# A change to a kernel

A Trainium2 kernel in Tile for eight cores. Each change is traced through the code before it is run; then its result is given, and at the end why.

## The inputs

From the reference program:

~~~python
kernel_name = 'mk_conv_seq_d2_conv_nchw128_4f1c5e'
~~~

The reference program's inputs, by name, type and shape, before any split over the cores:

~~~text
x: bfloat16 [4, 128, 64, 64]
L0_conv_norm_w: bfloat16 [128]
L0_conv_norm_b: bfloat16 [128]
L0_conv_qkv_w: bfloat16 [384, 128]
L0_conv_qkv_b: bfloat16 [384]
L0_conv_proj_w: bfloat16 [128, 128]
L0_conv_proj_b: bfloat16 [128]
L1_conv_w1: bfloat16 [128, 128, 3, 3]
L1_conv_g1: bfloat16 [128]
L1_conv_b1: bfloat16 [128]
L1_conv_w_off: bfloat16 [18, 128, 3, 3]
L1_conv_b_off: bfloat16 [18]
L1_conv_w2: bfloat16 [128, 128, 3, 3]
L1_conv_g2: bfloat16 [128]
L1_conv_b2: bfloat16 [128]
~~~

## The kernel

This version passes the check below.

~~~python
import numpy as np
import ml_dtypes
import concourse.bass as bass
import concourse.tile as tile
from concourse import mybir
from concourse.libnrt import get_dma_mask_from_physical
from concourse.replica_groups import CoreAddress, logical_to_physical_core_id
BF = mybir.dt.bfloat16
F32 = mybir.dt.float32
ACT = mybir.ActivationFunctionType
ALU = mybir.AluOpType
AX = mybir.AxisListType
ET = mybir.EngineType
GROUPS = [list(range(8))]
NARMS = 512
EARLY = 5
SCHEDULE = """
hx00 hy00 PT9:V PT3:V PT4:V hx01 hy01 hy11 hp00 PT12:V PT2:V hp01 G0e:SS PT11:V G0b:SVSS PT7:V PT5:S PT13:V
G0d:SVSS PT6:V PT0:V G0c:VSSS PT1:V PT14:V G0a:SSVV hx11 PT15:V PT10:V s3_2:S s7_2:S s1_1:V s0_1:S s3_0:V
s3_1:S s2_0:S s2_1:V s0_2:S s2_2:S s0_0:V s7_1:S s1_2:V s1_0:S s6_1:V s4_0:S hy10 hp11 hx10 c0_0 s5_0:V s5_2:S
s4_1:V s6_0:S s6_2:S c0_1 hp10 s4_2:S G1c:SVSV s7_0:S s5_1:S c0_2 G1b:SVSV G1e:SV PT8:V G1d:SVSS c1_0 G1a:SVVS
c1_1 c1_2 s10_1:S s13_2:V s14_2:S s8_0:V s11_2:S s9_1:S s8_1:V s9_2:S s10_2:S s11_1:V s9_0:S s15_1:V s10_0:S
s11_0:V s8_2:S s15_0:S s15_2:S s14_1:V s13_1:S s13_0:V s14_0:V fa s12_0:S s12_1:V c2_0 c2_1 s12_2:S c2_2 c3_4
c3_3
"""
def input_shard_spec():
    return {"x": (("core_a", "core_b"), None, None, None)}
def _consts():
    ident = np.eye(128, dtype=np.float32)
    E = np.zeros((128, 176), np.float32)
    E8 = np.zeros((128, 176), np.float32)
    sel = np.zeros((128, 4, 128), np.float32)
    for t in range(4):
        for m in range(32):
            if m < 25:
                E[32 * t + m, 60 + (m // 5) * 14 + m % 5] = 1.0
            k = 7 * t + m - 25
            if m >= 25 and k < 25:
                E8[32 * t + m, 60 + (k // 5) * 14 + k % 5] = 1.0
            for j in range(2):
                for ax in range(2):
                    if m < 25:
                        tap, shift = 4 * j + t, m
                    elif j == 0 and k < 25:
                        tap, shift = 8, k
                    else:
                        tap, shift = None, None
                    for ch in range(4):
                        if tap is None:
                            sel[32 * ch + 18, 2 * j + ax, 32 * t + m] = 5.0
                        else:
                            sel[32 * ch + 9 * ax + tap, 2 * j + ax, 32 * t + m] = 1.0
                            sel[32 * ch + 18, 2 * j + ax, 32 * t + m] = -((shift // 5 if ax == 0 else shift % 5) - 2)
    odd = (np.arange(128) // 32 % 2)[:, None, None]
    sel = np.concatenate([sel * (1 - odd), sel * odd], axis=1)
    cb = np.concatenate([ident, E, E8, sel.reshape(128, 1024)], axis=1).astype(ml_dtypes.bfloat16)
    grp = np.zeros((128, 128), np.float32)
    for g in range(32):
        grp[4 * g:4 * g + 4, 4 * g:4 * g + 4] = 0.25
    one18 = np.zeros((128, 2), np.float32)
    one18[18::32, 0] = 1.0
    pick = np.zeros((128, 3), np.float32)
    pick[0:16:2, 0] = -0.125
    pick[1:16:2, 1] = 0.125
    pick[0:16:2, 2] = 0.125
    cf = np.concatenate([grp * 0.75, one18, ident, pick], axis=1).astype(np.float32)
    pos = np.zeros((2, 32, 2048), np.float32)
    n = np.arange(2048)
    for hh in range(2):
        pos[hh, 18] = 1.0
        pos[hh, 19] = 32 * hh + n // 64
        pos[hh, 20] = n % 64
    seld = np.zeros((32, 18, 128), np.float32)
    p = np.arange(128)
    for t in range(9):
        for ax in range(2):
            seld[9 * ax + t, 2 * t + ax] = 1.0
            seld[19 + ax, 2 * t + ax] = 1.0
            seld[18, 2 * t + ax] = (t % 3 - 1 - p % 64) if ax else (t // 3 - 1 - p // 64)
    mask = np.zeros((2, 128, 2), np.float32)
    mask[1, :, 0] = 1.0
    mask[0, :, 1] = 1.0
    return cb, cf, mask, pos, seld
def kernel(tc, ins, outs):
    nc = tc.nc
    out = outs[0]
    x = ins["x"]
    V, S, T, G = nc.vector, nc.scalar, nc.tensor, nc.gpsimd
    cb_np, cf_np, mask_np, pos_np, seld_np = _consts()
    cb_d = nc.inline_tensor(cb_np, name="constb")
    cf_d = nc.inline_tensor(cf_np, name="constf")
    mk_d = nc.inline_tensor(mask_np, name="constm")
    pos_d = nc.inline_tensor(pos_np, name="constp")
    seld_d = nc.inline_tensor(seld_np, name="consts")
    from contextlib import ExitStack
    es = ExitStack()
    with es:
        P1 = es.enter_context(tc.sbuf_pool(name="persist", bufs=1))
        st_pool = es.enter_context(tc.sbuf_pool(name="small", bufs=1))
        ats = ExitStack()
        AT = ats.enter_context(tc.sbuf_pool(name="attn", bufs=1))
        x2 = x.rearrange("b c h w -> (b c) (h w)")
        mh = P1.tile([128, 1], F32, name="mh")
        V.memset(mh[:], -0.5)
        warm = P1.tile([128, 1], F32, name="warm")
        S.activation(warm[:], mh[:], ACT.Exp)
        xs = AT.tile([128, 4096], BF, name="xs")
        for i in range(4):
            nc.sync.dma_start(out=xs[:, i * 1024:(i + 1) * 1024], in_=x2[:, i * 1024:(i + 1) * 1024])
        cb = P1.tile([128, 1504], BF, name="cb")
        nc.scalar.dma_start(out=cb[:, 0:128], in_=cb_d[:, 0:128])
        wqkv = P1.tile([128, 3, 128], BF, name="wqkv")
        nc.scalar.dma_start(out=wqkv[:], in_=ins["L0_conv_qkv_w"].rearrange("(t d) c -> d t c", t=3))
        cf = P1.tile([128, 261], F32, name="cf")
        nc.scalar.dma_start(out=cf[:], in_=cf_d[:, :])
        wp = P1.tile([128, 128], BF, name="wp")
        nc.scalar.dma_start(out=wp[:], in_=ins["L0_conv_proj_w"][:, :])
        vec = P1.tile([128, 10], BF, name="vec")
        vnames = ["L0_conv_norm_w", "L0_conv_norm_b", None, None, None, "L0_conv_proj_b",
                  "L1_conv_g1", "L1_conv_b1", "L1_conv_g2", "L1_conv_b2"]
        nc.gpsimd.dma_start(out=vec[:, 0:1], in_=ins["L0_conv_norm_w"].rearrange("(c o) -> c o", o=1))
        nc.gpsimd.dma_start(out=vec[:, 1:2], in_=ins["L0_conv_norm_b"].rearrange("(c o) -> c o", o=1))
        nc.gpsimd.dma_start(out=vec[:, 2:5], in_=ins["L0_conv_qkv_b"].rearrange("(t d) -> d t", t=3))
        pid = nc.partition_id()
        h = pid % 2
        partner = nc.s_assert_within(pid + 1 - 2 * h, 0, 7)
        xq = AT.tile([128, 2048], BF, name="xq")
        nc.sync.dma_start(out=xq[:], in_=x2[:, bass.ds(h * 2048, 2048)])
        w1n = AT.tile([128, 128, 9], BF, name="w1n")
        nc.sync.dma_start(out=w1n[:], in_=ins["L1_conv_w1"].rearrange("o c a b -> o c (a b)"))
        w2n = AT.tile([128, 128, 9], BF, name="w2n")
        nc.sync.dma_start(out=w2n[:], in_=ins["L1_conv_w2"].rearrange("o c a b -> o c (a b)"))
        won = AT.tile([18, 128, 9], BF, name="won")
        nc.sync.dma_start(out=won[:], in_=ins["L1_conv_w_off"].rearrange("o c a b -> o c (a b)"))
        nc.sync.dma_start(out=cb[:, 128:1504], in_=cb_d[:, 128:1504])
        for i, n in enumerate(vnames):
            if n and i >= 5:
                nc.sync.dma_start(out=vec[:, i:i + 1], in_=ins[n].rearrange("(c o) -> c o", o=1))
        mk = P1.tile([128, 2], F32, name="mk")
        nc.sync.dma_start(out=mk[:], in_=mk_d[bass.ds(h, 1), :, :].rearrange("o p f -> (o p) f"))
        boff = P1.tile([128, 1], BF, name="boff")
        G.memset(boff[:], 0.0)
        for i in range(4):
            nc.sync.dma_start(out=boff[32 * i:32 * i + 18, :], in_=ins["L1_conv_b_off"].rearrange("(c o) -> c o", o=1))
        ident = cb[:, 0:128]
        Em = cb[:, 128:304]
        Em8 = cb[:, 304:480]
        sel = cb[:, 480:1504].rearrange("p (g j m) -> p g j m", g=2, j=4)
        grp = cf[:, 0:128]
        idf = cf[:, 130:258]
        pick = cf[0:16, 258:261]
        def smalls(n, f=1, dt=F32, p=128):
            return st_pool.tile([p, f], dt, name=n)
        xT = AT.tile([128, 32, 130], BF, name="xT")
        G.memset(xT[:, :, 128:130], 1.0)
        one = P1.tile([128, 1], F32, name="one")
        G.memset(one[:], 1.0)
        yp = P1.tile([128, 34, 66], BF, name="yp")
        G.memset(yp[:], 0.0)
        o1 = P1.tile([128, 38, 70], BF, name="o1")
        G.memset(o1[:], 0.0)
        w1T = P1.tile([128, 9, 128], BF, name="w1T")
        w2T = P1.tile([128, 9, 128], BF, name="w2T")
        woT = P1.tile([128, 9, 32], BF, name="woT")
        G.memset(woT[:], 0.0)
        qq = AT.tile([128, 2048], BF, name="qq")
        Wf = P1.tile([128, 128], BF, name="Wf")
        fb = P1.tile([128, 1], F32, name="fb")
        EPS = 1e-5
        ybnd = P1.tile([128, 2, 64], BF, name="ybnd")
        yrcv = P1.tile([128, 8, 2, 64], BF, name="yrcv")
        z1 = AT.tile([128, 32, 64], BF, name="z1")
        pay = AT.tile([128, 384], BF, name="pay")
        rcv = AT.tile([128, 8, 384], BF, name="rcv")
        hal = AT.tile([128, 2, 192], BF, name="hal")
        bn1 = smalls("bn1", 30)
        def dummies(n, pool, name):
            pd = pool.tile([128, 512], F32, name=name)
            for _ in range(n):
                T.matmul(pd[:], ident, xs[:, 0:512], start=True, stop=True)
        def bn_moments(tag, bns, st=None):
            mv = smalls(tag + "mv", 2)
            if st is None:
                st = smalls(tag + "st", 3)
            V.bn_aggr(mv[:], bns[:])
            V.tensor_scalar(mv[:, 1:2], mv[:, 1:2], EPS, None, ALU.add)
            V.tensor_copy(st[:, 0:1], mv[:, 0:1])
            V.tensor_scalar(st[:, 2:3], mv[:, 0:1], -0.125, None, ALU.mult)
            V.scalar_tensor_tensor(st[:, 1:2], mv[:, 0:1], mv[:, 0:1], mv[:, 1:2], ALU.mult, ALU.add)
            alls = st_pool.tile([128, 8, st.shape[1]], F32, name=tag + "all")
            return st, alls
        def bn_affine(tag, alls, gcol, bcol):
            sm = smalls(tag + "sm", alls.shape[2])
            V.tensor_reduce(sm[:], alls[:].rearrange("p r f -> p f r"), axis=AX.X, op=ALU.add)
            nm = sm[:, 2:3]
            nv = smalls(tag + "nv")
            V.scalar_tensor_tensor(nv[:], sm[:, 0:1], nm, sm[:, 1:2], ALU.mult, ALU.add)
            rr = smalls(tag + "rr")
            G.tensor_tensor(rr[:], nv[:], mh[:], ALU.pow)
            aa = smalls(tag + "aa")
            V.tensor_tensor(aa[:], rr[:], vecf[:, gcol:gcol + 1], ALU.mult)
            bb = smalls(tag + "bb")
            V.scalar_tensor_tensor(bb[:], nm, aa[:], vecf[:, bcol:bcol + 1], ALU.mult, ALU.add)
            return aa, bb, sm
        with tc.psum_pool(name="ps", bufs=4) as psS, tc.psum_pool(name="pacc", bufs=2) as psA, \
                tc.sbuf_pool(name="pT", bufs=4) as pTp, tc.sbuf_pool(name="ox", bufs=2) as oxp, \
                tc.manual_schedule(engines={ET.PE, ET.Activation, ET.DVE}):
            vecf = P1.tile([128, 10], F32, name="vecf")
            def tokens(g):
                pt = psS.tile([128, 8, 128], BF, name="ps")
                for i in range(8):
                    kt = g * 8 + i
                    T.transpose(pt[:, i, :], xs[:, kt * 128:(kt + 1) * 128], ident)
                return lambda eng: eng(xT[:, g * 8:(g + 1) * 8, 0:128], pt[:])
            def conv_weights(k):
                wn, wT, m = ((w1n, w1T, 128), (w2n, w2T, 128), (won, woT, 18))[k // 3]
                t0 = 3 * (k % 3)
                pt = psS.tile([128, 3, 128], BF, name="ps")
                for t in range(3):
                    T.transpose(pt[:, t, 0:m], wn[:, :, t0 + t], ident[0:m, 0:m])
                return lambda eng: eng(wT[:, t0:t0 + 3, 0:m], pt[:, :, 0:m])
            bn = smalls("bn", 36)
            sums = smalls("sums", 4)
            junk = AT.tile([128, 512], BF, name="junk")
            dv, av = 0, 0
            for i in range(8):
                sl = xs[:, i * 512:(i + 1) * 512]
                if i in (1, 3):
                    S.activation(junk[:], sl, ACT.Copy, accum_out=sums[:, av:av + 1])
                    S.activation(junk[:], sl, ACT.Square, accum_out=sums[:, 2 + av:3 + av])
                    av += 1
                else:
                    V.bn_stats(bn[:, dv * 6:(dv + 1) * 6], sl)
                    dv += 1
            ev = tokens(0)
            setup = psA.tile([128, 2, 512], F32, name="acc")
            pA = setup[:, 0, :].rearrange("p (a b) -> p a b", a=4)
            gp = setup[:, 1, :]
            T.matmul(pA[:, 0, :], wqkv[:, 0, :], wqkv[:, 1, :], start=True, stop=True)
            pw = psS.tile([128, 128], BF, name="ps")
            T.transpose(pw[:], wp[:], ident)
            ev1 = tokens(1)
            ev(S.copy)
            At = smalls("At", 128, BF)
            S.mul(At[:], pA[:, 0, :], -1.0)
            wpT = smalls("wpT", 128, BF)
            S.copy(wpT[:], pw[:])
            T.matmul(pA[:, 1, :], wqkv[:, 2, :], wpT[:], start=True, stop=True)
            Wpv = smalls("Wpv", 128, BF)
            S.mul(Wpv[:], pA[:, 1, :], -1.0)
            ev1(S.copy)
            ev2 = tokens(2)
            dummies(2, psS, "ps")
            mv = smalls("mv", 2)
            s3 = smalls("s3", 2)
            V.tensor_reduce(s3[:], sums[:].rearrange("p (a b) -> p a b", a=2), axis=AX.X, op=ALU.add)
            V.bn_aggr(mv[:], bn[:])
            ms = smalls("ms", 3)
            V.tensor_scalar(s3[:], s3[:], 1.0 / 3072.0, None, ALU.mult)
            V.tensor_scalar(s3[:, 1:2], s3[:, 1:2], EPS / 0.75, None, ALU.add)
            V.tensor_tensor(ms[:, 0:1], mv[:, 0:1], s3[:, 0:1], ALU.add)
            V.tensor_tensor(s3[:, 1:2], mv[:, 1:2], s3[:, 1:2], ALU.add)
            V.scalar_tensor_tensor(ms[:, 1:2], mv[:, 0:1], mv[:, 0:1], s3[:, 1:2], ALU.mult, ALU.add)
            V.tensor_scalar(ms[:, 2:3], ms[:, 0:1], -1.0, None, ALU.mult)
            T.matmul(gp[:, 0:3], grp, ms[:], start=True, stop=True)
            gs = smalls("gs", 3)
            V.tensor_copy(gs[:], gp[:, 0:3])
            nv = smalls("nv")
            V.scalar_tensor_tensor(nv[:], gs[:, 0:1], gs[:, 2:3], gs[:, 1:2], ALU.mult, ALU.add)
            rs = smalls("rs")
            G.tensor_tensor(rs[:], nv[:], mh[:], ALU.pow)
            V.tensor_copy(vecf[:, 0:5], vec[:, 0:5])
            a0 = smalls("a0")
            V.tensor_tensor(a0[:], rs[:], vecf[:, 0:1], ALU.mult)
            Ata = smalls("Ata", 128, BF)
            V.tensor_scalar(Ata[:], pA[:, 0, :], a0[:], None, ALU.mult)
            nb0 = smalls("nb0", 1, BF)
            V.scalar_tensor_tensor(nb0[:], gs[:, 0:1], a0[:], vecf[:, 1:2], ALU.mult, ALU.subtract)
            a0s = smalls("a0s")
            V.tensor_scalar(a0s[:], a0[:], 128.0 ** -0.5, None, ALU.mult)
            for k in range(5):
                conv_weights(k)(S.copy)
            def queries(i):
                pQ = psS.tile([128, 512], F32, name="ps")
                T.matmul(pQ[:], Ata[:], xq[:, i * 512:(i + 1) * 512], start=True, stop=True)
                return lambda: V.tensor_scalar(qq[:, i * 512:(i + 1) * 512], pQ[:], a0s[:], qb[:], ALU.mult, ALU.add)
            q0 = queries(0)
            T.matmul(gp[:, 3:4], At[:], nb0[:], start=True, stop=False)
            T.matmul(gp[:, 3:4], wqkv[:, 1, :], vec[:, 2:3], start=False, stop=True)
            dummies(5, psS, "ps")
            qb = smalls("qb")
            V.tensor_scalar(qb[:], gp[:, 3:4], a0s[:], None, ALU.mult)
            q0()
            ev2(V.tensor_copy)
            ORDER = (0, 3, 2, 1)
            pTs, accs, post = {}, {}, {}
            def s_step(i):
                kt, q0 = i % 32, ORDER[i // 32] * 512
                ps = psS.tile([128, 512], F32, name="ps")
                T.matmul(ps[:], xs[:, kt * 128:(kt + 1) * 128], qq[:, q0:q0 + 512], start=True, stop=True)
                pT = pTp.tile([128, 512], BF, name="pT")
                S.activation(pT[:], ps[:], ACT.Exp)
                pTs[i] = pT
            def av_step(i):
                kt, n = i % 32, i // 32
                if kt == 0:
                    accs[n] = psA.tile([128, 2, 512], F32, name="acc")
                for qt in range(4):
                    T.matmul(accs[n][:, qt // 2, (qt % 2) * 129:(qt % 2) * 129 + 129],
                             pTs[i][:, qt * 128:(qt + 1) * 128], xT[:, kt, 0:129],
                             start=(kt == 0 and qt % 2 == 0), stop=(kt == 31), skip_group_check=True)
            rcs = smalls("rcs", 16)
            def normalise(n):
                acc = accs[n]
                rc = rcs[:, 4 * n:4 * n + 4]
                ox = oxp.tile([128, 4, 128], BF, name="ox")
                for qt in range(4):
                    c0 = (qt % 2) * 129
                    V.reciprocal(rc[:, qt:qt + 1], acc[:, qt // 2, c0 + 128:c0 + 129])
                for qt in range(4):
                    c0 = (qt % 2) * 129
                    if n == 3 and qt % 2:
                        S.activation(ox[:, qt, :], acc[:, qt // 2, c0:c0 + 128], ACT.Copy, scale=rc[:, qt:qt + 1])
                    else:
                        V.tensor_scalar(ox[:, qt, :], acc[:, qt // 2, c0:c0 + 128], rc[:, qt:qt + 1], None, ALU.mult)
                post[n] = ox
            def untoken(n):
                po = psS.tile([128, 512], BF, name="ps")
                for qt in range(4):
                    T.transpose(po[:, qt * 128:(qt + 1) * 128], post[n][:, qt, :], ident)
                oxT = oxp.tile([128, 512], BF, name="oxT")
                V.tensor_copy(oxT[:], po[:])
                post[n] = oxT
            def project(n):
                qi = ORDER[n]
                pj = psS.tile([128, 512], F32, name="ps")
                T.matmul(pj[:], Wf[:], post[n][:], start=True, stop=True)
                yv = yp[:, 1 + 8 * qi:9 + 8 * qi, 1:65]
                V.scalar_tensor_tensor(yv, pj[:].rearrange("p (r c) -> p r c", c=64), fb[:],
                                       xq[:, qi * 512:(qi + 1) * 512].rearrange("p (r c) -> p r c", c=64), ALU.add, ALU.add)
            def weights_f():
                V.tensor_scalar(Wf[:], pA[:, 1, :], a0[:], None, ALU.mult)
                V.tensor_copy(vecf[:, 5:10], vec[:, 5:10])
                for g in (6, 8):
                    V.tensor_scalar(vecf[:, g:g + 1], vecf[:, g:g + 1], 8.0 ** 0.5, None, ALU.mult)
                T.matmul(gp[:, 4:5], Wpv[:], nb0[:], start=True, stop=False)
                T.matmul(gp[:, 4:5], wpT[:], vec[:, 4:5], start=False, stop=True)
                V.tensor_tensor(fb[:], gp[:, 4:5], vecf[:, 5:6], ALU.add)
            s_step(0)
            s_step(1)
            weights_f()
            for i in range(2, 130):
                if i < 128:
                    s_step(i)
                av_step(i - 2)
                if i == 8:
                    tokens(3)(V.tensor_copy)
                if i in (12, 15, 18):
                    queries({12: 3, 15: 2, 18: 1}[i])()
                if i in (45, 48, 51, 54):
                    conv_weights((i - 45) // 3 + 5)(V.tensor_copy)
                n = (i - 33) // 32
                if n >= 0 and n < 4:
                    k = (i - 33) % 32
                    if k == 0:
                        normalise(n)
                    if n < 3 and k == 5:
                        untoken(n)
                    if n < 3 and k == 8:
                        project(n)
                    if n == 1 and k == 9:
                        V.tensor_copy(ybnd[:, 0, :], yp[:, 1, 1:65])
                        V.tensor_copy(ybnd[:, 1, :], yp[:, 32, 1:65])
                        with tc.collective(replica_groups=GROUPS, shared_outs=[yrcv[:]], sems=1) as cc:
                            inc = cc.remote_dma_broadcast_einops(
                                yrcv[:].rearrange("p r a b -> p r (a b)"), ybnd[:].rearrange("p a b -> p (a b)"),
                                remote_sem=cc.sems[0], repeat="R p f -> S p R f")
                            cc.wait_inc(cc.sems[0], inc, acquire=[yrcv[:]])
                    if n == 2 and k == 20:
                        for (r, e, m) in ((0, 1, 0), (33, 0, 1)):
                            V.tensor_scalar(yp[:, r, 1:65], yrcv[:, bass.ds(partner, 1), e, :].rearrange("p o f -> p (o f)"),
                                            mk[:, m:m + 1], None, ALU.mult)
                        bofff = P1.tile([128, 1], F32, name="bofff")
                        V.tensor_tensor(bofff[:], boff[:], cf[:, 128:129], ALU.add)
            pzs = {(3, None): psA.tile([128, 2, 512], F32, name="acc")}
            def conv1_taps(ch, dxs, first, last, half=None):
                key = (ch, half)
                if first and ch != 3:
                    pzs[key] = psA.tile([128, 2, 512], F32, name="acc") if ch == 0 else psS.tile([128, 512], F32, name="ps")
                nr = 8 if half is None else 4
                row = 8 * ch + (4 if half else 0)
                pz = pzs[key][:, 0, :] if ch in (0, 3) else pzs[key][:, 0:64 * nr]
                for dx in dxs:
                    for dy in range(3):
                        T.matmul(pz, w1T[:, 3 * dx + dy, :], yp[:, row + dx:row + dx + nr, dy:dy + 64],
                                 start=(first and dx == dxs[0] and dy == 0), stop=(last and dx == dxs[-1] and dy == 2))
                if last:
                    n = {3: 0, 0: 1, 2: 2, 1: 3}[ch] + (1 if half else 0)
                    V.bn_stats(bn1[:, n * 6:(n + 1) * 6], pz)
                    S.copy(z1[:, row:row + nr, :], pz.rearrange("p (r c) -> p r c", c=64))
            conv1_taps(3, (0, 1, 2), True, True)
            untoken(3)
            conv1_taps(0, (0, 1), True, False)
            project(3)
            conv1_taps(2, (1, 2), True, False)
            conv1_taps(0, (2,), False, True)
            V.tensor_copy(pay[:, 0:192], z1[:, 0:3, :].rearrange("p a b -> p (a b)"))
            V.tensor_copy(pay[:, 192:384], z1[:, 29:32, :].rearrange("p a b -> p (a b)"))
            conv1_taps(2, (0,), False, True)
            conv1_taps(1, (0, 1, 2), True, True, 0)
            conv1_taps(1, (0, 1, 2), True, True, 1)
            row1, all1 = bn_moments("n1", bn1)
            with tc.collective(replica_groups=GROUPS, shared_outs=[rcv[:], all1[:]], sems=2) as cc:
                inc2 = cc.remote_dma_broadcast_einops(rcv[:], pay[:], remote_sem=cc.sems[1], repeat="R p f -> S p R f")
                inc = cc.remote_dma_broadcast_einops(all1[:], row1[:], remote_sem=cc.sems[0], repeat="R p f -> S p R f")
                cc.wait_inc(cc.sems[0], inc, acquire=[all1[:]])
                cc.wait_inc(cc.sems[1], inc2, acquire=[rcv[:]])
            dummies(6, psS, "ps")
            a1, b1, _ = bn_affine("n1", all1, 6, 7)
            dummies(10, psS, "ps")
            G.tensor_copy(hal[:, 0], rcv[:, bass.ds(partner, 1), 192:384].rearrange("p o f -> p (o f)"))
            G.tensor_copy(hal[:, 1], rcv[:, bass.ds(partner, 1), 0:192].rearrange("p o f -> p (o f)"))
            o1p = P1.tile([128, 8, 38, 14], BF, name="o1p")
            def panels(r0, r1):
                w = o1[:, r0:r1, 0:14]
                src = bass.AP(w.tensor, w.offset, [w.ap[0], [8, 8], [70, r1 - r0], [1, 14]])
                V.tensor_copy(o1p[:, :, r0:r1, :], src)
            NA = 12
            S.activation(o1[:, 3:3 + NA, 3:67], z1[:, 0:NA, :], ACT.Relu, bias=b1[:], scale=a1[:])
            ht = AT.tile([128, 2, 192], BF, name="ht")
            zt = AT.tile([128, 32 - NA, 64], BF, name="zt")
            V.tensor_scalar(zt[:], z1[:, NA:32, :], a1[:], b1[:], ALU.mult, ALU.add)
            V.tensor_scalar(o1[:, 3 + NA:35, 3:67], zt[:], 0.0, None, ALU.max)
            V.tensor_scalar(ht[:], hal[:], a1[:], b1[:], ALU.mult, ALU.add)
            for (r, e) in ((0, 0), (35, 1)):
                V.tensor_scalar(o1[:, r:r + 3, 3:67], ht[:, e, :].rearrange("p (a b) -> p a b", b=64),
                                0.0, mk[:, e:e + 1], ALU.max, ALU.mult)
            panels(0, 14)
            panels(14, 38)
        ats.close()
        AG = es.enter_context(tc.sbuf_pool(name="agp", bufs=1))
        ag = AG.tile([128, 8, 2, 1024], BF, name="ag")
        cvs = ExitStack()
        CV = cvs.enter_context(tc.sbuf_pool(name="cv", bufs=1))
        off = P1.tile([128, 512], BF, name="off")
        PT = CV.tile([112, 128, 128], BF, name="PT")
        wgt = CV.tile([128, 2, 2048], BF, name="wgt")
        Gs = CV.tile([112, 2, 9, 2, 8, 64], BF, name="Gs")
        smp = CV.tile([128, 16, 9, 2, 64], BF, name="smp")
        z2s = CV.tile([128, 2048], F32, name="z2s")
        bn2 = smalls("bn2", 30)
        fin = P1.tile([128, 2, 1024], BF, name="fin")
        engines = []
        def evac(dst, src):
            (V.tensor_copy if engines.pop(0) == "V" else S.copy)(dst, src)
        with tc.psum_pool(name="bk", bufs=7) as bk, tc.psum_pool(name="bk2", bufs=1) as bk2, tc.sbuf_pool(name="hat", bufs=2) as hp, \
                tc.manual_schedule(engines={ET.PE, ET.Activation, ET.DVE}):
            den = smalls("den", 32)
            G.tensor_scalar(den[:, 0:16], rcs[:], 1e25, None, ALU.is_le)
            G.tensor_scalar(den[:, 16:32], rcs[:], 1e-30, None, ALU.is_ge)
            okc = smalls("okc", 2)
            okf = smalls("okf", 1)
            def flags():
                V.tensor_reduce(okc[:, 0:1], lim[:, 0], axis=AX.X, op=ALU.min)
                V.tensor_reduce(okc[:, 1:2], den[:], axis=AX.X, op=ALU.min)
                V.tensor_tensor(okf[:], okc[:, 0:1], okc[:, 1:2], ALU.mult)
                V.tensor_scalar(row2[:, 3:4], okf[:], -1.0, 1.0, ALU.mult, ALU.add)
            row2 = smalls("row2", 4)
            def patches(R):
                pt = bk.tile([112, 8, 128], BF, name="bk")
                for i in range(8):
                    T.transpose(pt[:, i, :], o1p[:, i, 2 * R:2 * R + 8, :].rearrange("p r c -> p (r c)"), ident)
                evac(PT[:, 8 * R:8 * R + 8, :], pt[:])
            hb = {}
            def hat_abs(H, j, ax):
                hb[H, j, ax] = hp.tile([128, 1024], BF, name="hb%d" % ax)
                phs = []
                for _ in range(2):
                    phs.append(bk.tile([128, 512], F32, name="bk"))
                for c in (0, 2, 1, 3):
                    k = slice(64 * (c // 2), 64 * (c // 2) + 64)
                    T.matmul(phs[c // 2][:, (c % 2) * 256:(c % 2) * 256 + 256], sel[k, c % 2, 2 * j + ax, :],
                             off[k, 256 * H:256 * H + 256], start=True, stop=True)
                for i in range(2):
                    S.activation(hb[H, j, ax][:, i * 512:(i + 1) * 512], phs[i][:], ACT.Abs)
            def hat_prod(H, j):
                for ax in range(2):
                    V.tensor_scalar(hb[H, j, ax][:], hb[H, j, ax][:], 1.0, -1.0, ALU.min, ALU.add)
                V.tensor_tensor(wgt[:, j, 1024 * H:1024 * H + 1024], hb[H, j, 0][:], hb[H, j, 1][:], ALU.mult)
            def weights(H, taps, avals):
                pgs = {(t, a): bk.tile([112, 8, 64], F32, name="bk") for a in avals for t in taps}
                for b in range(8):
                    for (t, a), pg in pgs.items():
                        tl = t % 4
                        sh = (a + t // 3) * 14 + b + t % 3
                        rows = slice(0, 128) if t == 8 else slice(32 * tl, 32 * tl + 32)
                        em = Em8 if t == 8 else Em
                        wv = wgt[rows, 0 if t == 8 else t // 4, :].rearrange("p (R a C b) -> p a b R C", a=2, b=8, C=8)
                        T.matmul(pg[:, b, :], em[rows, 60 - sh:60 - sh + 112], wv[:, a, b, 8 * H:8 * H + 8],
                                 start=True, stop=True)
                for (t, a), pg in pgs.items():
                    evac(Gs[:, H, t, a], pg[:])
            def sample(R, c0, nb):
                H = R // 8
                pb = bk.tile([128, 512], F32, name="bk")
                for i in range(nb):
                    blk = R * 8 + c0 + i
                    T.matmul(pb[:, i * 144:(i + 1) * 144], PT[:, blk, :], Gs[:, H, :, :, :, blk - 64 * H],
                             start=True, stop=True)
                evac(smp[:, R, :, :, 8 * c0:8 * (c0 + nb)].rearrange("p t a (i b) -> p (t a) i b", b=8),
                     pb[:, 0:nb * 144].rearrange("p (i ta b) -> p ta i b", i=nb, b=8))
            pzs = {}
            def conv2(ch, t0, t1, half=None):
                key = (ch, half)
                if t0 == 0:
                    pzs[key] = bk.tile([128, 512], F32, name="bk") if ch == 3 else bk2.tile([128, 512], F32, name="bk2")
                nr = 4 if half is None else 2
                r0 = 4 * ch + (2 if half else 0)
                pz = pzs[key][:, 0:128 * nr]
                for t in range(t0, t1):
                    T.matmul(pz.rearrange("p (R f) -> p R f", R=nr), w2T[:, t, :],
                             smp[:, r0:r0 + nr, t].rearrange("p R a c -> p R (a c)"), start=(t == 0), stop=(t == 8))
                if t1 == 9:
                    n = ch + (1 if half else 0)
                    V.bn_stats(bn2[:, n * 6:(n + 1) * 6], pz)
                    S.copy(z2s[:, r0 * 128:(r0 + nr) * 128], pz)
            T4, T8 = (0, 1, 2, 3), (4, 5, 6, 7)
            def step(u):
                u, engs = (u + ":").split(":")[:2]
                engines.extend(engs)
                k, v = u[0], u[1:]
                if k == "P":
                    patches(int(v[1:]))
                elif k == "s":
                    R, c = v.split("_")
                    sample(int(R), 3 * int(c), (3, 3, 2)[int(c)])
                elif k == "h":
                    if v[0] == "p":
                        hat_prod(int(v[1]), int(v[2]))
                    else:
                        hat_abs(int(v[1]), int(v[2]), "xy".index(v[0]))
                elif k == "G":
                    taps, av = {"a": (T4, (0,)), "b": (T4, (1,)), "c": (T8, (0,)), "d": (T8, (1,)), "e": ((8,), (0, 1))}[v[1]]
                    weights(int(v[0]), taps, av)
                elif k == "c":
                    ch, p = int(v[0]), int(v[2])
                    if p < 3:
                        conv2(ch, 3 * p, 3 * p + 3)
                    else:
                        conv2(ch, 0, 9, p - 3)
                elif k == "w":
                    T.matmul(bk.tile([128, 512], F32, name="bk")[:], ident, cb[:, 128:640], start=True, stop=True)
                elif u == "fa":
                    flags()
                else:
                    raise ValueError(u)
                assert not engines
            units = SCHEDULE.split()
            for H in range(2):
                pz = bk.tile([128, 512], F32, name="bk")
                for i in range(9):
                    for c in range(4):
                        dx, dy = ((1, 2, 0) if (H, c) == (0, 0) else (1, 0, 2))[i // 3], i % 3
                        r0 = 2 + 16 * H + 4 * c + dx
                        T.matmul(pz[32 * c:32 * c + 32, 0:256], woT[:, 3 * dx + dy, :], o1[:, r0:r0 + 4, 2 + dy:66 + dy],
                                 start=(i == 0), stop=(i == 8))
                    if H and i == EARLY:
                        step(units.pop(0))
                        step(units.pop(0))
                if H:
                    V.tensor_scalar(off[:, 256:512], pz[:, 0:256], bofff[:], None, ALU.add)
                else:
                    S.activation(off[:, 0:256], pz[:, 0:256], ACT.Identity, bias=bofff[:])
            lim = CV.tile([128, 2, 512], BF, name="lim")
            G.tensor_scalar(lim[:, 0], off[:], 2.0, None, ALU.is_le)
            G.tensor_scalar(lim[:, 1], off[:], -2.0, None, ALU.is_ge)
            G.tensor_tensor(lim[:, 0], lim[:, 0], lim[:, 1], ALU.mult)
            for u in units:
                step(u)
        with tc.psum_pool(name="pst2", bufs=1) as pst, tc.manual_schedule(engines={ET.Activation, ET.DVE}):
            row2, all2 = bn_moments("n2", bn2, row2)
            with tc.collective(replica_groups=GROUPS, shared_outs=[all2[:]], sems=1) as cc:
                inc = cc.remote_dma_broadcast_einops(all2[:], row2[:], remote_sem=cc.sems[0], repeat="R p f -> S p R f")
                cc.wait_inc(cc.sems[0], inc, acquire=[all2[:]])
            a2, b2, sm2 = bn_affine("n2", all2, 8, 9)
            def yc(ch):
                return yp[:, 1 + 8 * ch:9 + 8 * ch, 1:65]
            def zc(ch):
                return z2s[:, ch * 512:(ch + 1) * 512]
            def fc(ch):
                return fin[:, ch // 2, (ch % 2) * 512:(ch % 2) * 512 + 512]
            def rows(ap):
                return ap.rearrange("p (r c) -> p r c", c=64)
            V.scalar_tensor_tensor(rows(zc(0)), rows(zc(0)), a2[:], yc(0), ALU.mult, ALU.add)
            V.tensor_scalar(fc(0), zc(0), b2[:], 0.0, ALU.add, ALU.max)
            for ch in (1, 2, 3):
                S.activation(fc(ch), zc(ch), ACT.Identity, bias=b2[:], scale=a2[:])
                V.tensor_tensor(rows(fc(ch)), rows(fc(ch)), yc(ch), ALU.add)
                V.tensor_scalar(fc(ch), fc(ch), 0.0, None, ALU.max)
            pfl = pst.tile([128, 512], F32, name="pst")
            T.matmul(pfl[0:1, 0:1], sm2[:, 3:4], one[:], start=True, stop=True)
            badi = smalls("badi", 1, mybir.dt.int32, 1)
            V.tensor_copy(badi[:], pfl[0:1, 0:1])
        cvs.close()
        ow = out.rearrange("b c (h r) w -> b h c (r w)", h=2)
        ov = out.rearrange("b c (h q r) w -> b h q c (r w)", h=2, q=2)
        o4 = out.rearrange("b c (h q r) w -> b h q c (r w)", h=2, q=4)
        with tc.collective(replica_groups=GROUPS, shared_outs=[ag[:]], sems=14) as cc:
            for arm in tc.SwitchCoreId([ET.Pool, ET.SP, ET.Activation], n=NARMS):
                r = arm.logical % 8
                first = arm.logical - r
                cores = {k: logical_to_physical_core_id(first + k, arm.pa.node_id) for k in range(8)}
                root = CoreAddress.from_physical(cores[0])
                masks = {k: get_dma_mask_from_physical(cores[k], cores[0]) for k in range(1, 8)}
                if r:
                    for q in range(2):
                        cc.remote_dma(ag[:, r, q], fin[:, q], remote_sem=cc.sems[2 * r - 2 + q], pid=root.pnc,
                                      routing_id=root.rid, dma_engine_mask=masks[r])
                else:
                    for p in range(4):
                        (nc.scalar if p in (0, 3) else nc.sync).dma_start(
                            out=o4[0, 0, p], in_=fin[:, p // 2, (p % 2) * 512:(p % 2) * 512 + 512])
                    cc.wait_entry_barrier(synchronizes=[])
                    for q in range(2):
                        for k in range(1, 8):
                            cc.wait_inc(cc.sems[2 * k - 2 + q], bin(masks[k]).count("1"), acquire=[ag[:, k, q]])
                    for q in range(2):
                        for k in range(1, 8):
                            (nc.sync if bin(masks[k]).count("1") == 16 else nc.scalar).dma_start(
                                out=ov[k // 2, k % 2, q], in_=ag[:, k, q])
        bad = nc.values_load(badi[0:1, 0:1], min_val=0, max_val=65535,
                             skip_runtime_bounds_check_because="a count of flagged rows, used only in a comparison")
        with tc.If(bad > 0, preferred_fallthrough_block=False):
            sl = ExitStack()
            SB = sl.enter_context(tc.sbuf_pool(name="slow", bufs=1))
            W2 = sl.enter_context(tc.sbuf_pool(name="slow2", bufs=2))
            PS = sl.enter_context(tc.psum_pool(name="slowps", bufs=2))
            PA = sl.enter_context(tc.psum_pool(name="slowacc", bufs=2))
            def gather(src):
                with tc.collective(replica_groups=GROUPS, stream="exact", shared_outs=[ag[:]], sems=1) as cc:
                    inc = cc.remote_dma_broadcast_einops(agf, src, remote_sem=cc.sems[0], repeat="R p f -> S p R f")
                    cc.wait_inc(cc.sems[0], inc, acquire=[ag[:]])
            agf = ag[:].rearrange("p r q f -> p r (q f)")
            img = SB.tile([128, 66, 66], BF, name="img")
            win = SB.tile([128, 34, 66], BF, name="win")
            V.memset(img[:], 0.0)
            even = nc.s_assert_within(pid - h, 0, 6)
            def image(half):
                return agf[:, bass.ds(even + half, 1), :].rearrange("p o (r c) -> p (o r) c", c=64)
            xf = SB.tile([128, 4096], BF, name="xf")
            nc.sync.dma_start(out=xf[:], in_=x2[:, :])
            xo = SB.tile([128, 2048], BF, name="xo")
            nc.sync.dma_start(out=xo[:], in_=x2[:, bass.ds(h * 2048, 2048)])
            xt = SB.tile([128, 32, 130], BF, name="xt")
            V.memset(xt[:, :, 128:130], 1.0)
            for kt in range(32):
                pt = PS.tile([128, 128], BF, name="s")
                T.transpose(pt[:], xf[:, kt * 128:(kt + 1) * 128], ident)
                V.tensor_copy(xt[:, kt, 0:128], pt[:])
            qs = SB.tile([128, 2048], BF, name="qs")
            for i in range(4):
                pQ = PS.tile([128, 512], F32, name="s")
                T.matmul(pQ[:], Ata[:], xo[:, i * 512:(i + 1) * 512], start=True, stop=True)
                V.tensor_scalar(qs[:, i * 512:(i + 1) * 512], pQ[:], a0s[:], qb[:], ALU.mult, ALU.add)
            yl = SB.tile([128, 2048], BF, name="yl")
            with tc.For_i(0, 2048, 128) as q0:
                qt = SB.tile([128, 128], BF, name="qt")
                V.tensor_copy(qt[:], qs[:, bass.ds(q0, 128)])
                mx = SB.tile([128, 8], F32, name="mx")
                for kc in range(8):
                    ps = PS.tile([128, 512], F32, name="s")
                    T.matmul(ps[:], qt[:], xf[:, kc * 512:(kc + 1) * 512], start=True, stop=True)
                    V.tensor_reduce(mx[:, kc:kc + 1], ps[:], axis=AX.X, op=ALU.max)
                nm = SB.tile([128, 1], F32, name="nm")
                V.tensor_reduce(nm[:], mx[:], axis=AX.X, op=ALU.max)
                V.tensor_scalar(nm[:], nm[:], -1.0, None, ALU.mult)
                acc = PA.tile([128, 512], F32, name="a")
                for kc in range(8):
                    ps = PS.tile([128, 512], F32, name="s")
                    T.matmul(ps[:], qt[:], xf[:, kc * 512:(kc + 1) * 512], start=True, stop=True)
                    pe = W2.tile([128, 512], BF, name="pe")
                    S.activation(pe[:], ps[:], ACT.Exp, bias=nm[:])
                    for i in range(4):
                        pt = PS.tile([128, 128], BF, name="s")
                        T.transpose(pt[:], pe[:, i * 128:(i + 1) * 128], ident)
                        pT = W2.tile([128, 128], BF, name="pTs")
                        V.tensor_copy(pT[:], pt[:])
                        kt = 4 * kc + i
                        T.matmul(acc[:, 0:129], pT[:], xt[:, kt, 0:129], start=(kt == 0), stop=(kt == 31))
                rc = SB.tile([128, 1], F32, name="rcs")
                V.reciprocal(rc[:], acc[:, 128:129])
                ox = SB.tile([128, 128], BF, name="oxs")
                V.tensor_scalar(ox[:], acc[:, 0:128], rc[:], None, ALU.mult)
                pt = PS.tile([128, 128], BF, name="s")
                T.transpose(pt[:], ox[:], ident)
                oxT = SB.tile([128, 128], BF, name="oxTs")
                V.tensor_copy(oxT[:], pt[:])
                pj = PS.tile([128, 128], F32, name="s")
                T.matmul(pj[:], Wf[:], oxT[:], start=True, stop=True)
                V.scalar_tensor_tensor(yl[:, bass.ds(q0, 128)], pj[:], fb[:], xo[:, bass.ds(q0, 128)], ALU.add, ALU.add)
            def window():
                V.tensor_copy(win[:], img[:, bass.ds(h * 32, 34), :])
            gather(yl[:])
            for half in range(2):
                V.tensor_copy(img[:, 1 + 32 * half:33 + 32 * half, 1:65], image(half))
            window()
            def stats(tag, zs, gcol, bcol):
                bns = SB.tile([128, 24], F32, name=tag + "bns")
                for ch in range(4):
                    V.bn_stats(bns[:, ch * 6:(ch + 1) * 6], zs[:, ch * 512:(ch + 1) * 512])
                row, allr = bn_moments(tag, bns)
                with tc.collective(replica_groups=GROUPS, stream="exact", shared_outs=[allr[:]], sems=1) as cc:
                    inc = cc.remote_dma_broadcast_einops(allr[:], row[:], remote_sem=cc.sems[0], repeat="R p f -> S p R f")
                    cc.wait_inc(cc.sems[0], inc, acquire=[allr[:]])
                return bn_affine(tag, allr, gcol, bcol)[:2]
            zs = SB.tile([128, 2048], F32, name="zs")
            zb = SB.tile([128, 2048], BF, name="zb")
            for ch in range(4):
                pz = PS.tile([128, 512], F32, name="s")
                for t in range(9):
                    T.matmul(pz[:], w1T[:, t, :], win[:, 8 * ch + t // 3:8 * ch + t // 3 + 8, t % 3:t % 3 + 64],
                             start=(t == 0), stop=(t == 8))
                V.tensor_copy(zs[:, ch * 512:(ch + 1) * 512], pz[:])
            a1s, b1s = stats("s1", zs, 6, 7)
            V.tensor_copy(zb[:], zs[:])
            gather(zb[:])
            for half in range(2):
                S.activation(img[:, 1 + 32 * half:33 + 32 * half, 1:65], image(half), ACT.Relu, bias=b1s[:], scale=a1s[:])
            window()
            oT = SB.tile([128, 32, 128], BF, name="oT")
            flat = xf
            V.tensor_copy(flat[:].rearrange("p (r c) -> p r c", c=64), img[:, 1:65, 1:65])
            for kt in range(32):
                pt = PS.tile([128, 128], BF, name="s")
                T.transpose(pt[:], flat[:, kt * 128:(kt + 1) * 128], ident)
                V.tensor_copy(oT[:, kt, :], pt[:])
            rhs = SB.tile([32, 2048], F32, name="rhs")
            nc.sync.dma_start(out=rhs[:], in_=pos_d[bass.ds(h, 1), :, :].rearrange("o p f -> (o p) f"))
            for ch in range(4):
                pz = PS.tile([128, 512], F32, name="s")
                for t in range(9):
                    T.matmul(pz[0:32, :], woT[:, t, :], win[:, 8 * ch + t // 3:8 * ch + t // 3 + 8, t % 3:t % 3 + 64],
                             start=(t == 0), stop=(t == 8))
                V.tensor_scalar(rhs[0:18, ch * 512:(ch + 1) * 512], pz[0:18, :], bofff[0:18, :], None, ALU.add)
            sd = SB.tile([32, 18, 128], F32, name="sd")
            nc.sync.dma_start(out=sd[:], in_=seld_d[:, :, :])
            sm = SB.tile([128, 9 * 2048], BF, name="sm")
            with tc.For_i(0, 9, 1) as t:
                sx = SB.tile([32, 2, 128], F32, name="sx")
                V.tensor_copy(sx[:], sd[:, bass.ds(2 * t, 2), :])
                for ch in range(4):
                    cs = slice(ch * 512, (ch + 1) * 512)
                    pu = PS.tile([128, 512], F32, name="s")
                    T.matmul(pu[:], sx[:, 0, :], rhs[:, cs], start=True, stop=True)
                    ux = SB.tile([128, 512], F32, name="ux")
                    V.tensor_copy(ux[:], pu[:])
                    pu = PS.tile([128, 512], F32, name="s")
                    T.matmul(pu[:], sx[:, 1, :], rhs[:, cs], start=True, stop=True)
                    hy = SB.tile([128, 512], F32, name="hy")
                    S.activation(hy[:], pu[:], ACT.Abs)
                    V.tensor_scalar(hy[:], hy[:], 1.0, -1.0, ALU.min, ALU.add)
                    acc = PA.tile([128, 512], F32, name="a")
                    for kt in range(32):
                        hx = W2.tile([128, 512], F32, name="hx")
                        V.tensor_scalar(hx[:], ux[:], -2.0 * kt, None, ALU.add)
                        S.activation(hx[:], hx[:], ACT.Abs)
                        V.tensor_scalar(hx[:], hx[:], 1.0, -1.0, ALU.min, ALU.add)
                        wt = W2.tile([128, 512], BF, name="wt")
                        V.tensor_tensor(wt[:], hx[:], hy[:], ALU.mult)
                        T.matmul(acc[:], oT[:, kt, :], wt[:], start=(kt == 0), stop=(kt == 31))
                    V.tensor_copy(sm[:, bass.ds(t * 2048 + ch * 512, 512)], acc[:])
            for ch in range(4):
                pz = PS.tile([128, 512], F32, name="s")
                for t in range(9):
                    T.matmul(pz[:], w2T[:, t, :], sm[:, t * 2048 + ch * 512:t * 2048 + ch * 512 + 512],
                             start=(t == 0), stop=(t == 8))
                V.tensor_copy(zs[:, ch * 512:(ch + 1) * 512], pz[:])
            a2s, b2s = stats("s2", zs, 8, 9)
            V.scalar_tensor_tensor(zs[:], zs[:], a2s[:], yl[:], ALU.mult, ALU.add)
            S.activation(zb[:], zs[:], ACT.Relu, bias=b2s[:])
            gather(zb[:])
            for r in range(8):
                nc.sync.dma_start(out=ow[r // 2, r % 2], in_=agf[:, r, :])
            sl.close()
~~~

## The check

Each version is built for the chip and then run in the instruction-level simulator with its race detector on. The run must end, and the outputs must be finite and agree with the reference within bounds. A version can fail by a data race, a semaphore race, a deadlock, NaN or inf, wrong values, a read of memory that it has not written, or a refusal by the build. The simulator fills memory that was never written with NaN and refuses most reads of bytes that still belong to an earlier tile. Tile gives a tile its slot at its first write; tiles of one tag take their slots in the order in which the code first writes them, while other ready work may be reordered; a deadlock over slots is found when the kernel is built. The race detector takes semaphore waits and drains, with what follows from them, as order. Queue order serves between TensorE's matmuls and transposes, except in the row-tile case below; on another engine it does not order a compute instruction's write after an earlier compute instruction's read, whatever the distance. It also counts as data races, when nothing orders them, two engines on one PSUM bank and 32-partition quadrant, reads included; two matmuls from different row tiles of one tiling mode into one bank and quadrant; and two Pool instructions in which different Q7 cores both read or both write the same 16 partitions, the cores being counted from each operand's start partition. A wait on an engine's compute instruction covers its earlier compute instructions. Most reads of SBUF or PSUM bytes last written under another tensor's name are refused, padding included.

## Change 1, to the kernel above

~~~diff
--- before.py
+++ after.py
@@ -15,13 +15,13 @@
 NARMS = 512
 EARLY = 5
 SCHEDULE = """
-hx00 hy00 PT9:V PT3:V PT4:V hx01 hy01 hy11 hp00 PT12:V PT2:V hp01 G0e:SS PT11:V G0b:SVSS PT7:V PT5:S PT13:V
-G0d:SVSS PT6:V PT0:V G0c:VSSS PT1:V PT14:V G0a:SSVV hx11 PT15:V PT10:V s3_2:S s7_2:S s1_1:V s0_1:S s3_0:V
-s3_1:S s2_0:S s2_1:V s0_2:S s2_2:S s0_0:V s7_1:S s1_2:V s1_0:S s6_1:V s4_0:S hy10 hp11 hx10 c0_0 s5_0:V s5_2:S
-s4_1:V s6_0:S s6_2:S c0_1 hp10 s4_2:S G1c:SVSV s7_0:S s5_1:S c0_2 G1b:SVSV G1e:SV PT8:V G1d:SVSS c1_0 G1a:SVVS
-c1_1 c1_2 s10_1:S s13_2:V s14_2:S s8_0:V s11_2:S s9_1:S s8_1:V s9_2:S s10_2:S s11_1:V s9_0:S s15_1:V s10_0:S
-s11_0:V s8_2:S s15_0:S s15_2:S s14_1:V s13_1:S s13_0:V s14_0:V fa s12_0:S s12_1:V c2_0 c2_1 s12_2:S c2_2 c3_4
-c3_3
+hx00 hy00 PT1:V hy01 hy10 hp00 PT9:V PT10:V PT0:V hx01 hx11 PT5:V PT3:V hp01 hy11 G0e:SS G0a:VSVS PT4:V PT13:S
+PT8:V G0d:SVSS PT2:V PT6:V G0c:SVSS PT7:V PT15:V G0b:VSSV hx10 PT12:V PT14:V s0_0:S s0_2:V s3_0:S s3_1:S
+s1_0:V s3_2:S s4_2:S s1_2:V s4_0:V s0_1:S s1_1:S s2_0:V s7_2:S s7_1:V s2_1:S s2_2:S s6_1:S s5_1:S hp11 s6_0:S
+s4_1:V s5_2:S PT11:V s7_0:S s5_0:S hp10 c0_0 G1d:SVSS c0_1 G1c:SVSS c0_2 s6_2:V G1e:SV G1b:SVSV c1_0 G1a:SVSV
+c1_1 c1_2 s15_2:S s13_1:V s13_2:S s11_1:S s8_1:V s14_1:S s9_1:V s12_0:S s9_2:V s10_2:S s11_2:V s10_0:S s15_1:V
+s10_1:S s14_2:V s11_0:S s15_0:S s14_0:V s9_0:S s8_0:S s12_1:S s12_2:S s13_0:V s8_2:V c3_4 c2_0 c2_1 c2_2 c3_3
+fa
 """
 def input_shard_spec():
     return {"x": (("core_a", "core_b"), None, None, None)}
@@ -420,11 +420,11 @@
             dummies(10, psS, "ps")
             G.tensor_copy(hal[:, 0], rcv[:, bass.ds(partner, 1), 192:384].rearrange("p o f -> p (o f)"))
             G.tensor_copy(hal[:, 1], rcv[:, bass.ds(partner, 1), 0:192].rearrange("p o f -> p (o f)"))
-            o1p = P1.tile([128, 8, 38, 14], BF, name="o1p")
-            def panels(r0, r1):
-                w = o1[:, r0:r1, 0:14]
-                src = bass.AP(w.tensor, w.offset, [w.ap[0], [8, 8], [70, r1 - r0], [1, 14]])
-                V.tensor_copy(o1p[:, :, r0:r1, :], src)
+            o1p = P1.tile([128, 2, 8, 22, 14], BF, name="o1p")
+            def panels(H):
+                w = o1[:, 16 * H:16 * H + 22, 0:14]
+                src = bass.AP(w.tensor, w.offset, [w.ap[0], [8, 8], [70, 22], [1, 14]])
+                V.tensor_copy(o1p[:, H], src)
             NA = 12
             S.activation(o1[:, 3:3 + NA, 3:67], z1[:, 0:NA, :], ACT.Relu, bias=b1[:], scale=a1[:])
             ht = AT.tile([128, 2, 192], BF, name="ht")
@@ -435,14 +435,16 @@
             for (r, e) in ((0, 0), (35, 1)):
                 V.tensor_scalar(o1[:, r:r + 3, 3:67], ht[:, e, :].rearrange("p (a b) -> p a b", b=64),
                                 0.0, mk[:, e:e + 1], ALU.max, ALU.mult)
-            panels(0, 14)
-            panels(14, 38)
+            panels(0)
+            panels(1)
         ats.close()
         AG = es.enter_context(tc.sbuf_pool(name="agp", bufs=1))
         ag = AG.tile([128, 8, 2, 1024], BF, name="ag")
         cvs = ExitStack()
         CV = cvs.enter_context(tc.sbuf_pool(name="cv", bufs=1))
         off = P1.tile([128, 512], BF, name="off")
+        oT = ag[:].rearrange("p r q f -> p (r q f)")[:, 0:5120].rearrange("p (h t c) -> p h t c", h=2, c=128)
+        oD = tc.dram_tile([2, 2560, 128], BF, name="oD")
         PT = CV.tile([112, 128, 128], BF, name="PT")
         wgt = CV.tile([128, 2, 2048], BF, name="wgt")
         Gs = CV.tile([112, 2, 9, 2, 8, 64], BF, name="Gs")
@@ -466,11 +468,20 @@
                 V.tensor_tensor(okf[:], okc[:, 0:1], okc[:, 1:2], ALU.mult)
                 V.tensor_scalar(row2[:, 3:4], okf[:], -1.0, 1.0, ALU.mult, ALU.add)
             row2 = smalls("row2", 4)
-            def patches(R):
-                pt = bk.tile([112, 8, 128], BF, name="bk")
-                for i in range(8):
-                    T.transpose(pt[:, i, :], o1p[:, i, 2 * R:2 * R + 8, :].rearrange("p r c -> p (r c)"), ident)
-                evac(PT[:, 8 * R:8 * R + 8, :], pt[:])
+            def positions(H, t0, t1, eng):
+                pt = bk.tile([128, 8, 128], BF, name="bk")
+                f = o1p[:, H].rearrange("p a b c -> p (a b c)")
+                for t in range(t0, t1):
+                    n = min(128, 2464 - 128 * t)
+                    T.transpose(pt[0:n, t - t0, :], f[:, 128 * t:128 * t + n], ident)
+                n = 32 if t1 == 20 else 128
+                eng(oT[:, H, t0:t1, :], pt[:, 0:t1 - t0, :])
+            def patches(H):
+                nc.sync.dma_start(out=oD[H].rearrange("(t p) c -> p t c", p=128), in_=oT[:, H])
+                for r in range(8):
+                    src = oD[H, 28 * r:28 * r + 112, :]
+                    ap = bass.AP(src.tensor, src.offset, [[128, 112], [22 * 14 * 128, 8], [1, 128]])
+                    nc.sync.dma_start(out=PT[:, 64 * H + 8 * r:64 * H + 8 * r + 8, :], in_=ap)
             hb = {}
             def hat_abs(H, j, ax):
                 hb[H, j, ax] = hp.tile([128, 1024], BF, name="hb%d" % ax)
@@ -530,7 +541,7 @@
                 engines.extend(engs)
                 k, v = u[0], u[1:]
                 if k == "P":
-                    patches(int(v[1:]))
+                    engines.clear()
                 elif k == "s":
                     R, c = v.split("_")
                     sample(int(R), 3 * int(c), (3, 3, 2)[int(c)])
@@ -569,6 +580,10 @@
                         step(units.pop(0))
                 if H:
                     V.tensor_scalar(off[:, 256:512], pz[:, 0:256], bofff[:], None, ALU.add)
+                    for k in range(2):
+                        for t in (0, 8, 16):
+                            positions(k, t, min(t + 8, 20), V.tensor_copy)
+                        patches(k)
                 else:
                     S.activation(off[:, 0:256], pz[:, 0:256], ACT.Identity, bias=bofff[:])
             lim = CV.tile([128, 2, 512], BF, name="lim")
~~~

### Trace

1. Hunks in the diff's order:
   - `SCHEDULE`: units reordered. Tags `bk`, `bk2`, `hb0`, `hb1` are touched, and `fa` moves to the end.
   - `o1p` becomes `[128, 2, 8, 22, 14]`; `panels(H)` copies rows 16H to 16H+21 of `o1`.
   - The calls become `panels(0)` and `panels(1)`.
   - `oT` is a view of `ag` (5120 bf16 elements per partition); `oD` is a DRAM tile `[2, 2560, 128]`.
   - The old `patches` becomes `positions` (PE transposes into a `bk` tile, then a copy to `oT`) and a `patches` made of DMAs (`oT` to `oD`, `oD` to `PT`).
   - The `P` unit now does only `engines.clear()`.
   - After the H=1 `off` add, six `positions` calls and two `patches` calls are issued.

2. Schedule: do units come before their inputs?
   - Each `G0x` follows `hp00`/`hp01` as needed: `G0e` and `G0a` come after `hp01`. `G1d` and `G1c` read `wgt[:,1]` and follow `hp11`; `G1e`, `G1b`, `G1a` follow `hp10`.
   - `c0_0` follows all twelve samples of rows 0 to 3. Rows 4 to 7 end with `s6_2`, before `c1_0`.
   - `c3_4` reads rows 14 and 15, whose six samples (`s15_2`, `s14_1`, `s15_1`, `s14_2`, `s15_0`, `s14_0`) precede it. `c2_0` follows rows 8 to 11, and `c3_3` follows rows 12 and 13.
   - Evacuation letters: `G0e:SS` has two tiles, `G0a:VSVS` four, `G1e:SV` two. The `PT` letters are cleared.
   - `fa` writes `row2[:, 3:4]` before `bn_moments` fills columns 0 to 2 and the collective sends the row. The dependence suspicion closes.

3. Could the new hat order deadlock on `hb1` with two slots? First writes go `hy00`, `hy01`, `hy10`, `hy11`. `hy10` needs the slot of `hy00`, whose last readers are the V lines of `hp00`, listed after `hy10`. Those V lines need only `hb[0,0,0]` and `hb[0,0,1]`, both made by earlier ACT work. V therefore reaches them without waiting for `hy10`, and ACT then proceeds. `hy11` takes the slot of `hy01` after `hp01`. For `hb0`, `hx11` follows `hp00` and `hx10` follows `hp01`. No cycle.

4. `panels`: does the source stay inside `o1`? For H=1, rows 16 to 37 of 38; column starts 8i with i up to 7 give 56+13=69 of 70. In bounds. The destination `o1p[:, H]` holds 8·22·14 = 2464 elements, all written. The source partition step is `w.ap[0]`, the tensor's own row. `o1p` grows from 8512 to 9856 bytes per partition, 1344 bytes; the free total is not formed here.

5. Index arithmetic of `patches`. Position q of panel i, local row a, column b is i·308+14a+b. The old patch R=8H+r used local rows 2r to 2r+7 of panel i, starting at 308i+28r, with 112 positions. The new pattern starts at `oD[H, 28*r]` with steps 128 elements (112 times) and 308·128 (8 times).
   - First, r=0, i=0: positions 0 to 111.
   - Middle, r=4, i=3: 924+112=1036 to 1147.
   - Last, r=7, i=7: 2156+196=2352 to 2463.

   The last position read is 2463, so rows 2464 to 2559 of `oD[H]` are never read. The destination `PT[:, 64H+8r : +8]` keeps the old block numbering, and its partitions come from dim 0.

6. `oT` and `ag`: the view needs 5120 of 16384 elements per partition. It carries the name `ag`, and its first write is the V copy in `positions`. The DMA to `oD` follows through tile tracking of the same bytes. A peer's write into root's `ag` needs that peer's final `fin`, hence `all2` from root, which comes after root's samples have consumed `PT`. No early overwrite appears.

7. Now `positions(H, t0, t1, eng)` by hand, with `pt` of shape `[128, 8, 128]` bf16, one 2 KiB bank.
   - t0=0, t1=8: n=min(128, 2464−128t)=128 for t=0 to 7. All eight columns of `pt` are written on 128 partitions, and the copy reads exactly `pt[:, 0:8, :]`. Closed.
   - t0=8, t1=16: t=15 gives 2464−1920=544, so n=128 throughout. Closed.
   - t0=16, t1=20: t=16 gives 416, t=17 gives 288, t=18 gives 160, so n=128. t=19 gives 2464−2432=32, so n=32.

   For t=19 the transpose is `T.transpose(pt[0:n, t - t0, :], f[:, 128*t:128*t+n], ident)`, writing `pt[0:32, 3, :]` only.

8. What does the evacuation read? The line `n = 32 if t1 == 20 else 128` sets n=32, but the next line is `eng(oT[:, H, t0:t1, :], pt[:, 0:t1 - t0, :])`, which does not use `n`. With t1−t0=4 it reads `pt[0:128, 0:4, :]`, including `pt[32:128, 3, :]`: partitions 32 to 127, bytes 768 to 1023 of the bank. Does anything write those bytes under this tile's name? The only writers of `pt` are the four transposes; t=16 to 18 fill columns 0 to 2, and t=19 fills column 3 on partitions 0 to 31. No memset exists. The Trainium skill's PSUM page says a matmul write can set written bits over a whole quadrant while inactive partitions keep their data, but partitions 32 to 127 lie in other quadrants, and n=32 fills its quadrant exactly. That effect cannot help.

9. Whose bytes are they? `bk` has 7 slots. First writes before this point: the H=0 `pz`, the H=1 `pz`, two for `hx00`, two for `hy00`, then t=0 to 7 as the seventh. The t=8 to 15 tile is eighth and t=16 to 19 ninth, so the ninth reuses a slot of an earlier `bk` tile. The bytes on partitions 32 to 127 were last written by that tile; for instance either `pz` covers bytes 0 to 1023 on all 128 partitions. The read therefore meets bytes belonging to an earlier tile, padding included.

10. Would the values matter? The rows land in `oT[32:128, H, 19, :]`, go to `oD` rows 2464 to 2559, and step 5 shows these are never fetched. The result would be numerically harmless, but the check refuses the read itself.

11. Remaining places. The V copy has one PSUM input and an SBUF output; the DMAs touch only SBUF and DRAM. The write to `oD` and the reads of `oD` are tracked as one tile, so the wait for landing that the Trainium skill's DMA page requires is supplied. No PE order problem appears: V's copies follow the `off` add and read only what PE writes.

12. Weighing: schedule, slots, indices and aliasing hold. The partial last transpose against a full 128-partition evacuation occurs on every core and every schedule, first at `positions(0, 16, 20, V.tensor_copy)`, before any sampling. The forecast is a refused read of bytes this tile never wrote.

Verdict before the run: it reads memory that it has not written, or goes out of bounds (chance of passing: 5 in 100).

### Result

The version read memory that it had not written, or went out of bounds.

~~~text
concourse.bass_interp.WorkerFailure: Worker process crashed during simulation: 1 (exit code 1), 2 (exit code 1), 3 (exit code 1), 4 (exit code 1), 5 (exit code 1), 6 (exit code 1), 7 (exit code 1), 8 (exit code 1)
Worker 1 raised RuntimeError: Attempt to read data for psum tensor bk_1769 (id: 177) accessed memory that's potentially conflicting with
- bk_1719 (line 490, id: 171)
(The other workers' errors are in this exception's `raised`, and on stderr.)
~~~

## Trying a fix

Steps 8 and 9 found it: `bk_1769` is the `positions(0, 16, 20, ...)` tile, and line 490, given for `bk_1719`, is `phs.append` in `hat_abs`. Copy and store must both stop at row 2464, or the store would read unwritten `oT`.

~~~diff
--- before.py
+++ after.py
@@ -475,8 +475,11 @@
                     n = min(128, 2464 - 128 * t)
                     T.transpose(pt[0:n, t - t0, :], f[:, 128 * t:128 * t + n], ident)
-                n = 32 if t1 == 20 else 128
-                eng(oT[:, H, t0:t1, :], pt[:, 0:t1 - t0, :])
+                full = min(t1, 19)
+                eng(oT[:, H, t0:full, :], pt[:, 0:full - t0, :])
+                if t1 == 20:
+                    eng(oT[0:32, H, 19, :], pt[0:32, 3, :])
             def patches(H):
-                nc.sync.dma_start(out=oD[H].rearrange("(t p) c -> p t c", p=128), in_=oT[:, H])
+                nc.sync.dma_start(out=oD[H, 0:2432, :].rearrange("(t p) c -> p t c", p=128), in_=oT[:, H, 0:19, :])
+                nc.sync.dma_start(out=oD[H, 2432:2464, :], in_=oT[0:32, H, 19, :])
                 for r in range(8):
                     src = oD[H, 28 * r:28 * r + 112, :]
~~~

The copies now read only what the transposes wrote, and the stores only what the copies wrote. 19 blocks of 128 rows plus 32 give 2464, and the last fetched row is 2463. No space is added, only one copy and one store per half. The remaining risk is a fault that the early stop hid, such as the reuse of `ag`, the hand-built `oD` pattern or the new unit order. The trace's index check makes a pass likely. Chance of passing: 77 in 100.

The patched version passed the check.

The run confirms the forecast: cutting copy and store at row 2464 ends the refused read, and no second fault shows; a chip run was not made. It is a cure, since the stale rows are neither copied nor stored. It adds no order beyond the new copy's and store's own dependences and undoes no part of the change, at the price of one copy and one store more per half. The change to the copy and the change to the store were tested only together. No other printed place needs mending.

## Why change 1 failed

The deciding rule is the stated check: most reads of bytes that still belong to an earlier tile are refused, V's copy here among them, whatever becomes of the values. Before the change the evacuation was protected by its shapes: each old `patches` call transposed eight 112-position blocks into a tile of 112 partitions, so the copy read exactly what the transposes had written.

By the code only the checker objects. The stale rows land in `oD` 2464 to 2559, while `PT` fetches at most 2156+196+111=2463.

The trace in hindsight. Steps 7 and 8 decided it. Step 9 counted the slots rightly: six `bk` tiles before `positions`, the third call being the ninth tile over seven slots. Its "for instance either `pz`" was only an example; line 490 shows that the earlier owner was a `hat_abs` tile, as its own list allowed. Step 5's bound of 2463, on which step 10 rests, recounts correctly, as do its offsets and step 4's 1344 bytes. The first result names eight crashed workers and prints the refusal for worker 1 only, which fits step 12's claim that it falls on every core. Step 4's open space total was settled when the build reached simulation. The patched version's pass bears out the steps on schedule, slots, indices and aliasing as far as the check reaches.

To carry over. When a flattened buffer is transposed in 128-wide blocks and its length is not a multiple of 128, compare the partitions the last short block writes in its PSUM tile with those the shared evacuation reads, and check that a computed remainder is really used in that slice.
